# A change to a kernel

A Trainium2 kernel in raw Bass. Each change is traced through the code before it is run; then its result is given, and at the end why.

## The inputs

The reference program's inputs, by name, type and shape:

~~~text
L0_attn_hidden_states: float32 [2, 512, 512]
L0_attn_qkv_w: float32 [512, 1536]
L0_attn_qkv_b: float32 [1536]
L0_attn_out_w: float32 [512, 512]
L0_attn_out_b: float32 [512]
L0_ffn_W_gate: float32 [1376, 512]
L0_ffn_W_up: float32 [1376, 512]
L0_ffn_W_down: float32 [512, 1376]
L1_attn_Win: float32 [64, 512]
L1_attn_bin: float32 [64]
L1_attn_ln1_w: float32 [4, 64]
L1_attn_ln1_b: float32 [4, 64]
L1_attn_phz_re: float32 [4, 64]
L1_attn_phz_im: float32 [4, 64]
L1_attn_lc_re: float32 [4, 64]
L1_attn_lc_im: float32 [4, 64]
L1_attn_sc_lin: float32 [4, 64]
L1_attn_ln2_w: float32 [4, 64]
L1_attn_ln2_b: float32 [4, 64]
L1_attn_W1: float32 [4, 256, 64]
L1_attn_b1: float32 [4, 256]
L1_attn_W2: float32 [4, 64, 256]
L1_attn_b2: float32 [4, 64]
L1_attn_lnl_w: float32 [64]
L1_attn_lnl_b: float32 [64]
L1_attn_Wout: float32 [512, 64]
L1_attn_bout: float32 [512]
L1_ffn_w_gate: float32 [8, 170, 64]
L1_ffn_w_up: float32 [8, 170, 64]
L1_ffn_w_down: float32 [8, 64, 170]
~~~

## The kernel

This version passes the check below. Parts that the changes do not touch are left out, as marked.

~~~python
import numpy as np
import concourse.bass as bass
from concourse import mybir
f32 = mybir.dt.float32
f32r = mybir.dt.float32r
bf16 = mybir.dt.bfloat16
ALU = mybir.AluOpType
ACT = mybir.ActivationFunctionType
AX = mybir.AxisListType
P = 128
B, S, E, H = 2, 512, 512, 32
D = E // H
NT = S // P
KC = E // P
FC = 11
# ... lines 16 to 72 left out
def turn_order():
    at = {}
    for i in range(4):
        at["stack", 0, i] = len(at)
    for s in range(SLOTS):
        if ctx_in(s) is not None:
            at["ctx", ctx_in(s)] = len(at)
        if stack_in(s):
            at["stack", *stack_in(s)] = len(at)
        if turn_in(s):
            at["p", *turn_in(s)] = len(at)
        if s == NORM_TURN:
            for kc in range(KC):
                at["xn", kc] = len(at)
        if s == LAST_DOWN:
            for kc in range(KC):
                at["ctxf", kc] = len(at)
    return at
TURN = turn_order()
TURNS = len(TURN)
assert TURNS % 2 == 0
U_QKV, U_FFN, U_DOWN, U_OUT = 0, 12, 12 + 2 * FC, 12 + 3 * FC
# ... lines 95 to 100 stand in the diff
HCOLS = FC * P
SIGN = oct_signs()
LAYER = [("centre", 1), ("var", 3), ("rsT", 1), ("spread", 7), ("centre", 1), ("var", 3), ("rsT", 1), ("spread", 2),
# ... lines 104 to 146 left out
def program(nc, A, out):
    at = [0]
    def sb(name, shape, dt, offset=None):
        size = int(np.prod(shape[1:])) * (2 if dt == bf16 else 4)
        if offset is None:
            offset = at[0]
            at[0] += (size + 31) // 32 * 32
        return nc.alloc_sbuf_tensor_at(name, shape, dt, offset=BASE + offset)
    BASE = (nc.sbuf_base + 31) // 32 * 32
    ident = sb("ident", [P, P], f32)
    maskL = sb("maskL", [P, P], bf16)
    maskR = sb("maskR", [P, P], bf16)
    rope = sb("rope", [P, 4, NT, D], f32)
# ... lines 160 to 166 stand in the diff
    b1v = sb("b1v", [P, 2 * DEPTH], f32)
    hb1v = sb("hb1v", [P, 2 * DEPTH], f32)
    hln = sb("hln", [P, 8], f32)
    hscl = sb("hscl", [P, 4], f32)
# ... lines 171 to 176 left out
    X = sb("X", [P, NT, E], f32)
    o_xn = at[0]
    XNh = sb("XNh", [P, KC, S], f32r)
    XNl = sb("XNl", [P, KC, S], f32r)
    o_qk = at[0]
    QK = [sb(f"QK{t}", [P, GROUPS, NT, 64], f32) for t in range(2)]
    TS = [sb(f"TS{t}", [P, 16, 64], f32r) for t in range(2)]
    V = sb("V", [P, NT, H * 32], f32)
# ... lines 185 to 199 left out
    tb = sb("tb", [P, 512], f32)
# ... lines 201 to 212 left out
    rx = [sb(f"rx{n}", [P, E], f32, offset=o_h + 8192 + 2048 * n) for n in range(2)]
    r1 = [sb(f"r1{n}", [P, E], f32, offset=o_h + 12288 + 2048 * n) for n in range(2)]
# ... lines 215 to 219 left out
    CTh = sb("CTh", [P, KC, S], f32r, offset=o_p)
    CTl = sb("CTl", [P, KC, S], f32r, offset=o_p + 8192)
    wc = [sb(f"wc{w}", [P, FLAT], f32, offset=o_p + 2720 * w) for w in range(3)]
    wa = [sb(f"wa{w}", [P, FLAT], f32, offset=o_p + 2720 * (3 + w)) for w in range(3)]
    wp = [sb(f"wp{w}", [P, FLAT], f32r, offset=o_p + 2720 * (9 + w)) for w in range(3)]
    wm = [sb(f"wm{w}", [P, FLAT], f32r, offset=o_p + 2720 * (12 + w)) for w in range(3)]
# ... lines 226 to 233 left out
    TAB = [sb(f"TAB{n}", [P, 2, S], f32, offset=o_stack + 8192 + 4096 * n) for n in range(2)]
# ... lines 235 to 261 left out
    tr = [bank(f"tr{n}") for n in range(2)]
# ... lines 263 to 265 left out
    QKV_BANKS = [[fb[0], sc[0], sc[1], sc[2]], [fb[1], cx, tr[0], tr[1]]]
# ... lines 267 to 273 left out
    def sem(name):
        return nc.alloc_semaphore(name)
    const_in = sem("const_in")
# ... lines 277 to 285 left out
    unit_ready = sem("unit_ready")
    down_used = sem("down_used")
    ones_set = sem("ones_set")
# ... lines 289 to 293 left out
    turned = sem("turned")
    tr_free = [sem(f"tr_free{n}") for n in range(2)]
    xh_ready = sem("xh_ready")
    f_ready = sem("f_ready")
    f_free = sem("f_free")
    r1_ready = sem("r1_ready")
    r2_ready = sem("r2_ready")
    qk_ready = sem("qk_ready")
# ... lines 302 to 313 left out
    ct_hi = sem("ct_hi")
# ... lines 315 to 324 left out
    wp_ready = sem("wp_ready")
    tern_ready = sem("tern_ready")
    tern_stored = sem("tern_stored")
# ... lines 328 to 356 left out
    tz_ready = sem("tz_ready")
    z_ready = sem("z_ready")
    y2_ready = sem("y2_ready")
# ... lines 360 to 365 stand in the diff
    mz_ready = sem("mz_ready")
    mu_ready = sem("mu_ready")
    o1_ready = sem("o1_ready")
# ... lines 369 to 377 left out
    s1_ready = sem("s1_ready")
    s1_free = sem("s1_free")
    fin = sem("fin")
# ... lines 381 to 387 stand in the diff
             enumerate(((E, HCOLS), (E, HCOLS), (HCOLS, E)))]
    def block_of(w, i, k, rows, width):
        return (0 if SIGN[i, k] > 0 else P * FLAT) + (i ^ k) * rows * width
    def arrangement():
        out = []
        for w in (W_GATE, W_UP, W_DOWN):
            rows, width = (C1, H8) if w != W_DOWN else (H8, C1)
            pitch = OCT * width if w == W_DOWN else HCOLS
            for i in range(OCT):
                for k in range(0, OCT, 2):
                    o0, o1 = (block_of(w, i, k + x, rows, width) for x in range(2))
                    src = bass.AP(tensor=tern_d[w].tensor, offset=o0, ap=[[width, rows], [o1 - o0, 2], [1, width]])
                    dst = bass.AP(tensor=arr_d[w].tensor, offset=i * rows * pitch + k * width,
                                  ap=[[pitch, rows], [width, 2], [1, width]])
                    out.append((dst, src))
            if w == W_DOWN:
                out.append((arr_d[w][HID1:, :], A["zeros"].rearrange("(p n) -> p n", n=E)))
            else:
                out.append((arr_d[w][:, HID1:], A["zeros"].rearrange("(p n) -> p n", p=E)))
        return out
    ARRANGE = arrangement()
    def wide(ap, n):
# ... lines 410 to 416 stand in the diff
            return (qkv_used, 3 * (3 * b + u // KC) + u % KC + 1) if u % KC < KC - 1 else (f_ready, FU * b + u + 1)
        if u < U_DOWN:
            return f_ready, FU * b + 12 + u - U_FFN + 1
# ... lines 420 to 425 left out
    def copied(b, key):
        n = use(b, key)
        return tr_free[n % 2], n // 2 + 1
    def stacked(t, g):
        src = QK[t][:, g, :, :].rearrange("p t (h d) -> p (t h) d", d=D).unsqueeze(2).broadcast_to([P, 16, 2, D])
        dst = TS[t][:, :, :].rearrange("p n (a c d) -> p n a c d", a=2, c=2)
        return (src, dst[:, :, :, 0, :], dst[:, :, :, 1, :]) if t == 0 else (src, dst[:, :, 0, :, :], dst[:, :, 1, :, :])
    def norm_use(k, kc):
        return kc if k == 0 else use(k - 1, ("xn", kc)) if k <= B else KC + TURNS * B + kc
# ... lines 435 to 441 stand in the diff
            for t in range(NT):
                sp.dma_start(X[:, t, :], x_d[0, t]).then_inc(x_in[t], 16)
                if t == 0:
                    sp.dma_start(ident[:, :], A["ident"]).then_inc(ident_in, 16)
            copies = list(ARRANGE)
            for b in range(B):
                for u in range(UNITS):
                    n = b * UNITS + u
                    if n >= RAW:
# ... lines 451 to 458 stand in the diff
                            sp.dma_start(wc[w][:, :], A["tern_w"][w]).then_inc(wc_in, 16)
                        for dst, src in ((centre_m[:, :], A["centre"]), (seq_mean[:, :], A["seq_mean"]), (vec[:, :], A["vec"]),
                                         (b1v[:, :], A["b1v"])):
                            sp.dma_start(dst, src).then_inc(small_in, 16)
                    if b == 0 and U_FFN + 5 <= u < U_DOWN:
                        if u == U_FFN + 5:
                            sp.wait_ge(tern_stored, 96)
                        for _ in range(6):
                            if copies:
                                sp.dma_start(*copies.pop(0)).then_inc(arranged, 16)
                    if b == 1 and u == 8:
                        sp.wait_ge(comb, 2 * NT)
                        sp.dma_start(x2_d[0].rearrange("t p e -> p t e"), X[:, :, :]).then_inc(x2_stored, 16)
                    if b == 1 and u == U_FFN:
                        sp.wait_ge(x2_stored, 16)
                        for t in range(NT):
                            sp.dma_start(X[:, t, :], x_d[1, t]).then_inc(x_in[t], 16)
            assert not copies
            sp.wait_ge(arranged, 16 * len(ARRANGE))
            sp.wait_ge(out_used, KC * B)
            sp.dma_start(winR[:, :, :], A["win"]).then_inc(wout_in, 16)
            sp.wait_ge(comb, 2 * NT * B)
            sp.dma_start(X20[:, :, :], x2_d[0].rearrange("t p e -> p t e")).then_inc(x20_in, 16)
            down_rows = arr_d[W_DOWN].rearrange("(c p) e -> p c e", p=P)
            sp.dma_start(F32(TD[:, :TD_PART, :]), down_rows[:, :TD_PART, :]).then_inc(td_in[0], 16)
            sp.dma_start(F32(TD[:, TD_PART:, :]), down_rows[:, TD_PART:, :]).then_inc(td_in[1], 16)
            for t in range(B * NT):
                b, i = divmod(t, NT)
                sp.wait_ge(fin, t + 1)
                sp.dma_start(out[b, i], X2[b][:, i, :]).then_inc(out_stored, 16)
            sp.wait_ge(out_stored, 16 * B * NT)
        @block.gpsimd
        def _(pool):
            nc.gpsimd.memset(half[:, :], -0.5).then_inc(ones_set, 1)
            nc.gpsimd.memset(V[:, :, :], 1.0).then_inc(ones_set, 1)
            def split(n):
                if not hi_by_act(n):
# ... lines 496 to 498 left out
                    nc.gpsimd.tensor_scalar(Wh[n % SPLIT][:, :], raw[n % RAW][:, :], 1.0, 0.0, ALU.mult, ALU.add).then_inc(hi_done, 1)
                pool.wait_ge(hi_done, n + 1)
                nc.gpsimd.tensor_tensor(Wl[n % SPLIT][:, :], raw[n % RAW][:, :], F32(Wh[n % SPLIT][:, :]),
# ... lines 502 to 512 stand in the diff
            def stack(b, g):
                for t in range(2):
                    n = 2 * (GROUPS * b + g) + t
                    if n >= 2:
                        b0, g0 = divmod(GROUPS * b + g - 1, GROUPS)
                        pool.wait_ge(turned, use(b0, ("stack", g0, 2 * t + 1)) + 1)
                    src, hi, lo = stacked(t, g)
                    if g:
                        nc.gpsimd.tensor_scalar(hi, src, 1.0, 0.0, ALU.mult, ALU.add).then_inc(ts_hi, 1)
                    pool.wait_ge(ts_hi, n + 1)
                    nc.gpsimd.tensor_tensor(lo, src, F32(hi), ALU.subtract).then_inc(ts_ready, 1)
            def polar():
                mult, add, sub = ALU.mult, ALU.add, ALU.subtract
# ... lines 526 to 547 left out
                step(nc.gpsimd.tensor_tensor(t[4], t[4], t[8], add))
                nc.gpsimd.tensor_tensor(t[5], im, t[2], mult).then_inc(polar_ready, 1)
                pool.wait_ge(polar_ready, 1)
            def norm_rstd(k):
                pool.wait_ge(mv_ready, NT * (k + 1))
                nc.gpsimd.tensor_scalar(vep[:, :], mv[:, :, 1], EPS, 1.0, ALU.add, ALU.mult).then_inc(eps_added, 1)
                pool.wait_ge(eps_added, k + 1)
                nc.gpsimd.tensor_tensor(rstd[:, :], vep[:, :], half[:, 0:NT], ALU.pow).then_inc(rstd_ready, 1)
            pool.wait_ge(ones_set, 2)
            norm_rstd(0)
            for b in range(B):
                u0 = UNITS * b
                for n in range(0, 9 if b else 11):
# ... lines 561 to 567 stand in the diff
                stack(b, 0)
                done = U_FFN + HEAD_UNITS + 1
                for j in range(PAIRS):
# ... lines 571 to 582 left out
            mult, add, sub = ALU.mult, ALU.add, ALU.subtract
            def table_start(l):
                if l >= 2:
                    pool.wait_ge(h_ready1, 1 + 2 * (l - 2) + 1)
                nc.gpsimd.tensor_scalar(TAB[l % 2][:, :, 0], ph[:, 4:6, l], 1.0, 0.0, mult, add).then_inc(tab_step, 1)
            def table_double(l, e):
                m, T = 1 << e, TAB[l % 2]
                base = l * (1 + 4 * 9) + 1 + 4 * e
                pool.wait_ge(tab_step, base)
                nc.gpsimd.tensor_scalar(tabA[:, :, 0:m], T[:, :, 0:m], T[:, 0, m - 1:m], 1.0, mult, mult).then_inc(tab_step, 1)
                nc.gpsimd.tensor_scalar(tabB[:, :, 0:m], T[:, :, 0:m], T[:, 1, m - 1:m], 1.0, mult, mult).then_inc(tab_step, 1)
                pool.wait_ge(tab_step, base + 2)
                nc.gpsimd.tensor_tensor(T[:, 0, m:2 * m], tabA[:, 0, 0:m], tabB[:, 1, 0:m], sub).then_inc(tab_step, 1)
                nc.gpsimd.tensor_tensor(T[:, 1, m:2 * m], tabB[:, 0, 0:m], tabA[:, 1, 0:m], add).then_inc(tab_step, 1)
            pool.wait_ge(turned, use(B - 1, ("p", PAIRS - 1, 4)) + 1)
# ... lines 598 to 601 left out
            nc.gpsimd.tensor_scalar(winH[:, :, :], winR[:, :, :], 1.0, 0.0, mult, add).then_inc(win_hi, 1)
# ... lines 603 to 651 left out
        def _(pe):
            def turn(b, key, blocks):
                n = use(b, key)
                if n >= 2:
                    pe.wait_ge(tr_free[n % 2], n // 2)
                for c, src in enumerate(blocks):
                    m = nc.tensor.transpose(tr[n % 2][:, c * P:(c + 1) * P], src, ident[:, :])
                m.then_inc(turned, 1)
# ... lines 660 to 676 left out
            def norm_turn(k):
                pe.wait_ge(xn_ready, NT * (k + 1))
                for kc in range(KC):
                    n = norm_use(k, kc)
                    if n >= 2:
                        pe.wait_ge(tr_free[n % 2], n // 2)
                    for t in range(NT):
                        m = nc.tensor.transpose(tr[n % 2][:, t * P:(t + 1) * P], NORM[k][1][:, t, kc * P:(kc + 1) * P], ident[:, :])
                    m.then_inc(turned, 1)
            def ffn_triple(b, triple):
                w, kc = divmod(triple, KC)
# ... lines 688 to 694 stand in the diff
                if kc == KC - 1:
# ... lines 696 to 702 stand in the diff
                        if t == 0:
                            n0 = norm_use(b, kc)
                            pe.wait_ge(tr_free[n0 % 2], n0 // 2 + 1)
                        wh, wl = unit(b, U_QKV + 4 * t + kc)
                        if b == 0 and t == 0 and kc == KC - 2:
                            pe.wait_ge(ones_set, 2)
                            pe.wait_ge(asum_ready, 3)
                            nc.tensor.matmul(cx[:, 0:3], V[:, 0, 0:P], asum[:, :], start=True, stop=True).then_inc(tot_ready, 1)
                        for i in range(NT):
# ... lines 712 to 718 left out
                            elif kc == 0 and t == 2:
                                pe.wait_ge(f_free, f0 + i + 1)
                            c = slice(i * P, (i + 1) * P)
                            m = passes(QKV_BANKS[t % 2][i][:, :], XNh[:, kc, c], XNl[:, kc, c], wh[:, :], wl[:, :], kc == 0, kc == KC - 1)
                            if kc == KC - 1:
                                m.then_inc(f_ready, 1)
# ... lines 725 to 728 left out
                pe.wait_ge(f_free, f0 + 8)
                for i in range(4):
                    stack_turn(b, 0, i)
                for s in range(SLOTS):
                    if score_in(s):
                        j, i = score_in(s)
                        g, n = j // 2, 5 * PAIRS * b + s
# ... lines 736 to 742 stand in the diff
                        if n >= 3:
                            pe.wait_ge(s_free, n - 2)
                        q, k = QS[g % 2], KS[g % 2]
# ... lines 746 to 759 left out
                    if s == LAST_DOWN:
                        for kc in range(2):
                            turn(b, ("ctxf", kc), [CN[:, t, kc * P:(kc + 1) * P] for t in range(NT)])
                    if down_in(s) is not None:
                        f = down_in(s)
                        pe.wait_ge(hs_ready, FC * b + f + 1)
# ... lines 766 to 772 stand in the diff
                            m = passes(dn[t][:, :], hsh[f % 2][:, c], hsl[f % 2][:, c], wh[:, :], wl[:, :], f == 0, f == FC - 1)
                        m.then_inc(down_used, 1)
                    if s == LAST_DOWN:
                        for kc in range(2, KC):
                            turn(b, ("ctxf", kc), [CN[:, t, kc * P:(kc + 1) * P] for t in range(NT)])
# ... lines 778 to 781 left out
                    if pv_in(s) and pv_in(s)[1] < NT:
                        g, kt = pv_in(s)
                        gp = PAIRS * b + 2 * g
# ... lines 785 to 791 stand in the diff
                            c = t_col(h % 2, kt)
                            m = nc.tensor.matmul(cx[32 * h:32 * h + 32, kt * P:S], V[:, kt, (4 * g + h) * 32:(4 * g + h + 1) * 32],
                                                 PT[(gp + h // 2) % 3][:, c:c + S - kt * P], start=kt == 0, stop=kt == NT - 1,
# ... lines 795 to 799 left out
                for kc in range(KC):
                    pe.wait_ge(*copied(b, ("ctxf", kc)))
                    pe.wait_ge(unit_ready, UNITS * b + U_OUT + kc + 1)
                    wh, wl = unit(b, U_OUT + kc)
                    for x, i in enumerate(OUT_TILES):
                        if kc == 0 and x == 2:
                            pe.wait_ge(*copied(b, ("ctxf", KC - 2)))
                            pe.wait_ge(*copied(b, ("ctxf", KC - 1)))
# ... lines 808 to 813 left out
            def hidden_item(n, b, f, mm, halfway):
                u = 2 * (FC * b + f) + mm
                if halfway == 0:
# ... lines 817 to 828 left out
                    if f == 0 and mm == 0:
                        for x in range(2):
                            last = norm_use(B + b, 2 + x)
                            pe.wait_ge(tr_free[last % 2], last // 2 + 1)
# ... lines 833 to 927 left out
        def _(act):
            def copy_out(n, dst):
                act.wait_ge(turned, n + 1)
                return nc.scalar.activation(dst, tr[n % 2][:, :], ACT.Copy)
            def stack_out(b, g, i):
                t, p = divmod(i, 2)
                n = use(b, ("stack", g, i))
                copy_out(n, (QS, KS)[t][g % 2][:, p, :]).then_inc(tr_free[n % 2], 1)
            def load_rows(w, T, done, chunks):
                for kc in chunks:
                    act.dma_start(F32(T[:, kc, :]), arr_d[w][kc * P:(kc + 1) * P, :]).then_inc(done, 16)
# ... lines 939 to 942 left out
            def norm_hi(k):
                for kc in range(KC):
                    copy_out(norm_use(k, kc), NORM[k][2][0][:, kc, :]).then_inc(xh_ready, 1)
            def split_hi(n):
# ... lines 947 to 950 left out
                nc.scalar.activation(Wh[n % SPLIT][:, :], raw[n % RAW][:, :], ACT.Copy).then_inc(hi_done, 1)
            def ffn_tanh(b, w):
                if w % 2 == 0:
                    n = FC * b + w // 2
                    act.wait_ge(f_ready, FU * b + 12 + w + 1)
# ... lines 956 to 959 left out
                    nc.scalar.activation(tb[:, :], fb[0][:, :], ACT.Tanh, scale=0.5).then_inc(tanh_ready, 1)
            def stack_hi(b, t):
                act.wait_ge(qk_ready, 8 * (b + 1))
                n = 2 * GROUPS * b + t
                if b:
                    act.wait_ge(turned, use(b - 1, ("stack", GROUPS - 1, 2 * t + 1)) + 1)
                act.wait_ge(ts_hi, n)
                src, hi, _ = stacked(t, 0)
                nc.scalar.activation(hi, src, ACT.Copy).then_inc(ts_hi, 1)
# ... lines 969 to 972 left out
                split_hi(u)
            magnitudes()
# ... lines 975 to 987 stand in the diff
                for i in (0, 2):
                    stack_out(b, 0, i)
                if b == 0:
                    act.wait_ge(tern_stored, 96)
                for s in range(SLOTS):
                    if score_in(s):
                        j, i = score_in(s)
                        n = 5 * PAIRS * b + s
                        if i == 0 and j >= 2:
                            act.wait_ge(turned, use(b, ("p", j - 2, 4)) + 1)
                        act.wait_ge(m_ready, n + 1)
                        for x, (hh, qt, c) in enumerate(S_BANKS[i]):
                            w = P * (qt + 1)
                            e = nc.scalar.activation(PR[j % 2][:, hh, p_off(qt):p_off(qt) + w], sc[n % 3][:, c:c + w], ACT.Exp,
                                                     bias=nm[:, j % 2, S_COL[i] + x:S_COL[i] + x + 1], scale=-1.0)
# ... lines 1003 to 1007 left out
                    if down_in(s + 1) is not None:
# ... lines 1009 to 1012 left out
                        nc.scalar.activation(hsh[f % 2][:, :], HT[:, f, :], ACT.Copy).then_inc(hs_hi, 1)
# ... lines 1014 to 1016 left out
                    if turn_in(s) and turn_in(s)[1] in T_BY_ACT:
# ... lines 1018 to 1022 left out
                        copy_out(n, PT[gp % 3][:, 512 * i:512 * i + 512]).then_inc(tr_free[n % 2], 1)
                    if pv_in(s) and pv_in(s)[1] == NT:
                        g = pv_in(s)[0]
                        act.wait_ge(pv_done, GROUPS * b + g + 1)
                        if g:
                            act.wait_ge(turned, use(b, ("ctx", g - 1)) + 1)
                        nc.scalar.activation(CU[:, :], cx[:, :], ACT.Copy).then_inc(cu_ready, 1)
                    if s == 5 * PAIRS:
                        if b:
                            act.wait_ge(x2_stored, 16)
                        act.dma_start(XB[:, :, :], (x2_d[0] if b else x_d[1]).rearrange("t p e -> p t e")).then_inc(xb_in, 16)
                    if s == NORM_TURN:
                        norm_hi(b + 1)
                    if b == B - 1 and s == LAST_DOWN - 1:
                        load_rows(W_UP, TU, tu_in, range(KC - 1))
                        for dst, src in ((w1T[:, :, :], A["w1T"]), (w2T[:, :, :, :], A["w2T"]), (woT[:, :], A["woT"]),
                                         (sel[:, :, :], A["sel"]), (bout[:, :], A["bout"].partition_broadcast(P))):
# ... lines 1040 to 1046 stand in the diff
                        load_rows(W_GATE, TG, tg_in, range(KC))
                if b == B - 1:
                    act.wait_ge(turned, use(b, ("ctxf", KC - 1)) + 1)
# ... lines 1050 to 1053 left out
                for i in OUT_TILES:
                    nc.scalar.activation(gt[i][:, :], dn[i][:, :], ACT.Tanh, scale=0.25).then_inc(dtanh, 1)
# ... lines 1056 to 1061 left out
            for step in STEPS1:
                kind = step[0]
                if kind == "item":
                    _, n, it = step
                    if it[0] == "hid" and it[3] == 0 and it[4] == 1:
# ... lines 1067 to 1073 left out
                        nc.scalar.activation(t1[f % 2][:, :], HB[2 * n1 % 4][:, :], ACT.Tanh, scale=scales[:, 0:1]).then_inc(t1_ready, 1)
                    nxt = items1()[n + AHEAD] if n + AHEAD < len(items1()) else None
                    if nxt and nxt[0] == "down":
# ... lines 1077 to 1081 left out
                        nc.scalar.activation(hsH[d % HS][:, :], H1[:, f, 256 * pr:256 * pr + 256], ACT.Copy).then_inc(hs1_hi, 1)
                    if it[0] == "down" and it[3] == FC - 1:
                        _, b, pr, f = it
                        act.wait_ge(d1_used, down_number(b, pr, f) + 1)
                        for t in range(2):
# ... lines 1087 to 1090 left out
                            nc.scalar.activation(t1[t][:, :], dn1[pr][t][:, :], ACT.Tanh, scale=scales[:, 1:2]).then_inc(d1_tanh, 1)
# ... lines 1092 to 1122 left out
        def _(dve):
            def minus_hi(n, dst, hi):
                nc.vector.tensor_tensor(dst, tr[n % 2][:, :], F32(hi), ALU.subtract).then_inc(tr_free[n % 2], 1)
            def stack_out(b, g, i):
                t, p = divmod(i, 2)
                n = use(b, ("stack", g, i))
                dve.wait_ge(turned, n + 1)
                nc.vector.tensor_copy((QS, KS)[t][g % 2][:, p, :], tr[n % 2][:, :]).then_inc(tr_free[n % 2], 1)
# ... lines 1131 to 1142 left out
            def norm_rows(k):
                dve.wait_ge(mv_ready, NT * (k + 1))
                dve.wait_ge(rstd_ready, k + 1)
                for t in range(NT):
                    nc.vector.tensor_scalar(NORM[k][1][:, t, :], NORM[k][0][:, t, :], mv[:, t, 0:1], rstd[:, t:t + 1],
                                            ALU.subtract, ALU.mult).then_inc(xn_ready, 1)
# ... lines 1149 to 1152 left out
            def ffn_out(b, w):
                n = FC * b + w // 2
                dve.wait_ge(f_ready, FU * b + 12 + w + 1)
                if w % 2 == 0:
# ... lines 1157 to 1159 left out
                    nc.vector.scalar_tensor_tensor(out=ab[:, :], in0=tb[:, :], scalar=1.0, in1=fb[0][:, :],
                                                   op0=ALU.add, op1=ALU.mult).then_inc(f_free, 1)
                else:
                    dve.wait_ge(*hidden(b, w - 1))
                    nc.vector.tensor_tensor(HT[:, w // 2, :], ab[:, :], fb[1][:, :], ALU.mult)\
                        .then_inc(f_free, 1)
            def qk_bias(b, t, i):
                n, r = 4 * t + i, 8 * b + 4 * t + i
                dve.wait_ge(f_ready, FU * b + n + 1)
                if r >= 2:
                    dve.wait_ge(r1_ready, r - 1)
                    dve.wait_ge(r2_ready, 2 * (r - 1))
                nc.vector.tensor_tensor(rx[r % 2][:, :], QKV_BANKS[t][i][:, :], qkv_bias[:, t * E:(t + 1) * E], ALU.add)\
# ... lines 1173 to 1179 stand in the diff
                y4 = r2[:, :].rearrange("p (h c d) -> p h c d", c=2, d=D // 2)
# ... lines 1181 to 1186 stand in the diff
                dve.wait_ge(r1_ready, r + 1)
                nc.vector.tensor_tensor(QK[t][:, :, i, :], r1[r % 2][:, :].rearrange("p (g c) -> p g c", c=64),
                                        r2[:, :].rearrange("p (g c) -> p g c", c=64), ALU.add).then_inc(qk_ready, 1)
# ... lines 1190 to 1196 stand in the diff
                if b == 0:
                    dve.wait_ge(tot_ready, 1)
                    mean = 1.0 / (OCT * H8 * C1)
# ... lines 1200 to 1206 left out
                    for w in range(3):
                        nc.vector.tensor_scalar(wa[w][:, :], wc[w][:, :], theta[:, 0, w:w + 1], None, ALU.is_gt).then_inc(tern_a, 1)
                        dve.wait_ge(tern_a, w + 1)
                        nc.vector.scalar_tensor_tensor(out=wm[w][:, :], in0=wc[w][:, :], scalar=theta[:, 1, w:w + 1], in1=wa[w][:, :],
                                                       op0=ALU.is_lt, op1=ALU.subtract).then_inc(tern_ready, 1)
                for t in range(2):
                    qk_bias(b, t, 0)
                    for i in range(NT):
                        qk_turned_part(b, t, i)
# ... lines 1216 to 1228 stand in the diff
                    stack_out(b, 0, i)
                for s in range(SLOTS):
                    if score_in(s):
# ... lines 1232 to 1238 left out
                        else:
                            for x, (hh, qt, c) in enumerate(S_BANKS[i]):
# ... lines 1241 to 1243 left out
                    if ctx_in(s) is not None:
                        g = ctx_in(s)
                        n = use(b, ("ctx", g))
                        dve.wait_ge(turned, n + 1)
# ... lines 1248 to 1250 left out
                        nc.vector.reciprocal(rinv[:, :], c3[:, :, D]).then_inc(rinv_ready, 1)
                        dve.wait_ge(rinv_ready, GROUPS * b + g + 1)
                        nc.vector.tensor_tensor(CN[:, :, g * 64:(g + 1) * 64].rearrange("p t (h d) -> p t h d", d=D),
                                                c3[:, :, 0:D].rearrange("p (t h) d -> p t h d", t=NT),
                                                rinv[:, :].rearrange("p (t h) -> p t h", t=NT).unsqueeze(3).broadcast_to([P, NT, 4, D]),
                                                ALU.mult).then_inc(tr_free[n % 2], 1)
# ... lines 1257 to 1260 left out
                    if down_in(s + 1) is not None:
                        f = down_in(s + 1)
                        dve.wait_ge(hs_hi, FC * b + f + 1)
                        nc.vector.tensor_tensor(hsl[f % 2][:, :], HT[:, f, :], F32(hsh[f % 2][:, :]), ALU.subtract).then_inc(hs_ready, 1)
                    if turn_in(s) and turn_in(s)[1] not in T_BY_ACT:
                        j, i = turn_in(s)
                        gp = PAIRS * b + j
                        if i == 1 and gp == 0:
                            dve.wait_ge(tern_stored, 96)
                        if i == 1 and gp >= 3:
                            dve.wait_ge(pv_done, (gp - 3) // 2 + 1)
                        n = use(b, ("p", j, i))
                        dve.wait_ge(turned, n + 1)
                        nc.vector.tensor_copy(PT[gp % 3][:, 512 * i:512 * i + 512], tr[n % 2][:, :])\
                            .then_inc(tr_free[n % 2], 1)
# ... lines 1276 to 1278 left out
                        norm_rows(b + 1)
                    if s == NORM_TURN:
                        norm_lo(b + 1)
# ... lines 1282 to 1288 stand in the diff
                    n = NT * b + x
                    dve.wait_ge(dtanh, n + 1)
                    nc.vector.scalar_tensor_tensor(out=ga[i][:, :], in0=gt[i][:, :], scalar=1.0, in1=dn[i][:, :],
                                                   op0=ALU.add, op1=ALU.mult).then_inc(ab_ready, 1)
                for x, i in enumerate(OUT_TILES):
# ... lines 1294 to 1296 left out
                for x, i in enumerate(OUT_TILES):
                    n = NT * b + x
                    dve.wait_ge(bias_step, 2 * NT * b + x + 1)
                    nc.vector.scalar_tensor_tensor(out=X[:, i, :], in0=gt[i][:, :], scalar=0.25, in1=X[:, i, :],
                                                   op0=ALU.mult, op1=ALU.add).then_inc(bias_step, 1)
                for x, i in enumerate(OUT_TILES):
                    dve.wait_ge(*((o_ready, (NT - 1) * b + x + 1) if x < NT - 1 else (out_used, KC * (b + 1))))
                    nc.vector.tensor_tensor(ga[i][:, :], ga[i][:, :], ob[x][:, :], ALU.mult).then_inc(comb, 1)
                for x, i in enumerate(OUT_TILES):
                    dve.wait_ge(comb, 2 * NT * b + x + 1)
                    dve.wait_ge(bias_step, 2 * NT * b + NT + x + 1)
                    nc.vector.scalar_tensor_tensor(out=X[:, i, :], in0=ga[i][:, :], scalar=0.25, in1=X[:, i, :],
                                                   op0=ALU.mult, op1=ALU.add).then_inc(comb, 1)
# ... lines 1310 to 1321 left out
            def normed(q):
                dve.wait_ge(rb_ready, q + 1)
                dve.wait_ge(ds_ready, q + 1)
                nc.vector.tensor_tensor(y_[:, :], dS[:, :], tr[0][:, :], ALU.mult).then_inc(y_ready, 1)
# ... lines 1326 to 1434 left out
S_COL = [0, 1, 3, 5, 6]
V_BIN, V_LN1, V_RE, V_IM, V_LRE, V_LIM, V_SCL, V_LN2, V_B2, V_LNL, NVEC = 0, 1, 9, 13, 17, 21, 25, 29, 37, 41, 43
def constants():
# ... lines 1438 to 1442 left out
    scale = np.float32(-0.25)
    rope = np.stack([c2 * scale, s2 * scale, c2, s2])
    rope = np.ascontiguousarray(rope.reshape(4, NT, P, D).transpose(2, 0, 1, 3))
# ... lines 1446 to 1454 left out
def layout(inputs):
# ... lines 1456 to 1459 left out
        for kc in range(KC):
# ... lines 1461 to 1473 left out
    v4 = [g[k].T for k in ("ln1_w", "ln1_b", "phz_re", "phz_im", "lc_re", "lc_im", "sc_lin", "ln2_w", "ln2_b", "b2")]
    vec = np.concatenate([g["bin"][:, None], *v4, g["lnl_w"][:, None], g["lnl_b"][:, None]], 1)
    win = np.zeros((P, KC, 192), np.float32)
    win[:, :, 64:128] = g["Win"].T.reshape(KC, P, C1).transpose(1, 0, 2)
    block1 = {
        "vec": np.concatenate([vec, vec], 0),
        "b1v": np.ascontiguousarray(g["b1"].reshape(DEPTH, 2, P).transpose(2, 0, 1).reshape(P, 2 * DEPTH)),
        "win": win,
        "w1T": np.concatenate([g["W1"].transpose(2, 0, 1)] * 2, 0),
        "w2T": np.ascontiguousarray(g["W2"].transpose(2, 0, 1).reshape(2, P, DEPTH, C1).transpose(1, 2, 0, 3)),
        "woT": np.concatenate([g["Wout"].T] * 2, 0),
        "bout": g["bout"],
        "tern_w": np.stack([np.asarray(inputs["L1_ffn_" + k]).transpose(0, 2, 1).reshape(P, FLAT) for k in ("w_gate", "w_up", "w_down")]),
    }
# ... lines 1488 to 1494 stand in the diff
    from concourse.bass_utils import run_bass_kernel_spmd
    nc = bacc.Bacc("TRN2", target_bir_lowering=False, num_devices=1)
    arrays = {name: np.ascontiguousarray(a) for name, a in {**layout(inputs), **constants()}.items()}
    A = {name: nc.dram_tensor(name, a.shape, mybir.dt.from_np(a.dtype), kind="ExternalInput").ap() for name, a in arrays.items()}
    out = nc.dram_tensor("out", (B, NT, P, E), f32, kind="ExternalOutput").ap()
    program(nc, A, out)
    r = run_bass_kernel_spmd(nc, [arrays], core_ids=[0])
    return r.results[0]["out"].reshape(B, S, E)
~~~

## The check

Each version is built for the chip and then run in the instruction-level simulator with its race detector on. The run must end, and the outputs must be finite and agree with the reference within bounds. A version can fail by a data race, a semaphore race, a deadlock, NaN or inf, wrong values, a read of memory that it has not written, or a refusal by the build. The simulator fills memory that was never written with NaN and refuses most reads of bytes that still belong to an earlier tile.

## Change 1, to the kernel above

~~~diff
--- before.py
+++ after.py
@@ -95,6 +95,7 @@
 UNITS = U_OUT + KC
 HI_BY_ACT = U_FFN + 4
 ROPE_SPLITS = [[[11], [12], [13], [14], [], [], [], []], [[9], [10], [11], [12], [13], [14], [], []]]
+COS_BY_DVE = ()
 RAW, SPLIT = 4, 5
 W_GATE, W_UP, W_DOWN = range(3)
 FLAT = OCT * H8 * C1 // P
@@ -160,7 +161,9 @@
     centre_m = sb("centre_m", [P, P], f32)
     seq_mean = sb("seq_mean", [P, B], f32)
     o_bias = at[0]
-    qkv_bias = sb("qkv_bias", [P, 3 * E], f32)
+    qkv_bias = sb("qkv_bias", [P, 2 * E], f32)
+    v_bias = sb("v_bias", [P, KC], f32)
+    at[0] += E * 4 - 32
     out_bias = sb("out_bias", [P, E], f32)
     half = sb("half", [P, 8], f32)
     vec = sb("vec", [P, NVEC], f32)
@@ -360,6 +363,7 @@
     conv_step = sem("conv_step")
     im_ready = sem("im_ready")
     v_ready = sem("v_ready")
+    v_written = sem("v_written")
     yn_ready = sem("yn_ready")
     m_ready1 = sem("m_ready1")
     mt_ready = sem("mt_ready")
@@ -381,7 +385,7 @@
     pre_ready = sem("pre_ready")
     bias1 = sem("bias1")
     scale_ready = sem("scale_ready")
-    x_d, w_d, qkvb_d, outb_d = A["x"], A["w0"], A["qkv_b"], A["out_b"]
+    x_d, w_d, outb_d = A["x"], A["w0"], A["out_b"]
     x2_d = nc.dram_tensor("x2_scratch", (B, NT, P, E), f32, kind="Internal").ap()
     tern_d = [nc.dram_tensor(f"tern{w}", (2, P * FLAT), f32, kind="Internal").ap() for w in range(3)]
     arr_d = [nc.dram_tensor(f"arranged{w}", shape, f32, kind="Internal").ap() for w, shape in
@@ -410,7 +414,7 @@
         return ap.unsqueeze(1).broadcast_to([P, n, ap.shape[-1]])
     def F32(t):
         return t.bitcast(f32)
-    FU = 12 + 2 * FC
+    FU, FV = 12 + 2 * FC, 8 + 2 * FC
     def unit_free(n):
         b, u = divmod(n, UNITS)
         if u < U_FFN:
@@ -435,7 +439,7 @@
     def use(b, key):
         return KC + TURNS * b + TURN[key]
     def hidden(b, w):
-        return f_free, FU * b + 12 + w + 1
+        return f_free, FV * b + 8 + w + 1
     with nc.Block() as block:
         @block.sync
         def _(sp):
@@ -451,8 +455,8 @@
                         sp.wait_ge(unit_ready, n - RAW + 1)
                     sp.dma_start(raw[n % RAW][:, :], w_d[u]).then_inc(raw_in[n % RAW], 16)
                     if b == 0 and u == RAW - 1:
-                        sp.dma_start(qkv_bias[:, :], qkvb_d.partition_broadcast(P)).then_inc(const_in, 16)
-                        for dst, src in ((rope[:, :, :, :], A["rope"]), (tb[:, 0:2 * P], A["mask"]),
+                        sp.dma_start(qkv_bias[:, :], A["qk_bias"].partition_broadcast(P)).then_inc(const_in, 16)
+                        for dst, src in ((rope[:, :, :, :], A["rope"]), (tb[:, 0:2 * P], A["mask"]), (v_bias[:, :], A["v_bias"]),
                                          (out_bias[:, :], outb_d.partition_broadcast(P))):
                             sp.dma_start(dst, src).then_inc(const_in, 16)
                         for w in range(3):
@@ -502,11 +506,11 @@
                                         ALU.subtract).then_inc(unit_ready, 1)
             def rope_cos(b, t, i):
                 r = 8 * b + 4 * t + i
-                pool.wait_ge(f_free, FU * b + 4 * t + i + 1)
+                pool.wait_ge(f_free, FV * b + 4 * t + i + 1)
                 if r >= 2:
                     pool.wait_ge(qk_ready, r - 1)
                 if r == 0:
-                    pool.wait_ge(const_in, 64)
+                    pool.wait_ge(const_in, 80)
                 nc.gpsimd.tensor_tensor(r1[r % 2][:, :].rearrange("p (h d) -> p h d", d=D),
                                         rx[r % 2][:, :].rearrange("p (h d) -> p h d", d=D),
                                         wide(rope[:, 2 * t, i, :], H), ALU.mult).then_inc(r1_ready, 1)
@@ -561,7 +565,8 @@
                     split(u0 + n)
                 for t in range(2):
                     for i in range(NT):
-                        rope_cos(b, t, i)
+                        if i not in COS_BY_DVE:
+                            rope_cos(b, t, i)
                         for n in ROPE_SPLITS[b][4 * t + i]:
                             split(u0 + n)
                 pool.wait_ge(qk_ready, 8 * (b + 1))
@@ -688,7 +693,7 @@
                 if kc == 0:
                     pe.wait_ge(unit_ready, UNITS * b + U_FFN + w + 1)
                     if w != 1:
-                        pe.wait_ge(f_free, FU * b + (12 + w - 1 if w else 9))
+                        pe.wait_ge(*((f_free, FV * b + 8 + w - 1) if w else (v_written, NT * b + 1)))
                 wh, wl = unit(b, U_FFN + w)
                 c = slice(kc * P, (kc + 1) * P)
                 m = passes(fb[w % 2][:, :], wh[:, c], wl[:, c], XNh[:, kc, :], XNl[:, kc, :], kc == 0, kc == KC - 1)
@@ -696,7 +701,7 @@
                     m.then_inc(f_ready, 1)
             norm_turn(0)
             for b in range(B):
-                f0 = FU * b
+                f0 = FV * b
                 for t in range(3):
                     for kc in range(KC):
                         pe.wait_ge(unit_ready, UNITS * b + U_QKV + 4 * t + kc + 1)
@@ -736,7 +741,7 @@
                         if n == 0:
                             pe.wait_ge(mask_ready, 2)
                         if s == 0:
-                            pe.wait_ge(f_free, f0 + 12)
+                            pe.wait_ge(v_written, NT * (b + 1))
                         if i == 0:
                             for x in range(4):
                                 pe.wait_ge(*copied(b, ("stack", g, x)))
@@ -766,7 +771,7 @@
                         pe.wait_ge(unit_ready, UNITS * b + U_DOWN + f + 1)
                         if f == 0:
                             pe.wait_ge(s_free, 5 * PAIRS * (b + 1))
-                            pe.wait_ge(f_free, f0 + FU)
+                            pe.wait_ge(f_free, f0 + FV)
                         wh, wl = unit(b, U_DOWN + f)
                         for t in range(NT):
                             c = slice(t * P, (t + 1) * P)
@@ -785,7 +790,7 @@
                         if kt == 0:
                             for x in range(5):
                                 pe.wait_ge(*copied(b, ("p", 2 * g + 1, x)))
-                            pe.wait_ge(f_free, f0 + 12)
+                            pe.wait_ge(v_written, NT * (b + 1))
                             if GROUPS * b + g:
                                 pe.wait_ge(cu_ready, GROUPS * b + g)
                         for h in range(4):
@@ -975,13 +980,19 @@
             for b in range(B):
                 for u in range(5 if b else RAW, HI_BY_ACT):
                     split_hi(UNITS * b + u)
-                if b == 0:
-                    for w in range(3):
-                        act.wait_ge(tern_ready, w + 1)
-                        nc.scalar.activation(wp[w][:, :], F32(wm[w][:, :]), ACT.Copy, scale=-1.0).then_inc(wp_ready, 1)
-                        act.wait_ge(wp_ready, w + 1)
-                        for x, src in enumerate((wp[w], wm[w])):
-                            act.dma_start(tern_d[w][x].rearrange("(p n) -> p n", p=P), F32(src[:, :])).then_inc(tern_stored, 16)
+                    if b == 0 and u == 10:
+                        for w in range(3):
+                            act.wait_ge(tern_ready, w + 1)
+                            nc.scalar.activation(wp[w][:, :], F32(wm[w][:, :]), ACT.Copy, scale=-1.0).then_inc(wp_ready, 1)
+                            act.wait_ge(wp_ready, w + 1)
+                            for x, src in enumerate((wp[w], wm[w])):
+                                act.dma_start(tern_d[w][x].rearrange("(p n) -> p n", p=P), F32(src[:, :])).then_inc(tern_stored, 16)
+                for i in range(NT):
+                    act.wait_ge(f_ready, FU * b + 9 + i)
+                    if b == 0 and i == 0:
+                        act.wait_ge(ones_set, 2)
+                    nc.scalar.activation(V[:, i, :].rearrange("p (h c) -> p h c", c=32)[:, :, 0:D],
+                                         QKV_BANKS[0][i][:, :].rearrange("p (h d) -> p h d", d=D), ACT.Copy).then_inc(v_written, 1)
                 for t in range(2):
                     stack_hi(b, t)
                 ffn_tanh(b, 0)
@@ -1040,7 +1051,9 @@
                             act.dma_start(dst, src).then_inc(small1_in, 16)
                     if s == LAST_DOWN:
                         for kc in range(KC):
-                            copy_out(use(b, ("ctxf", kc)), CTh[:, kc, :]).then_inc(ct_hi, 1)
+                            n = use(b, ("ctxf", kc))
+                            act.wait_ge(turned, n + 1)
+                            nc.scalar.activation(CTh[:, kc, :], tr[n % 2][:, :], ACT.Identity, bias=v_bias[:, kc:kc + 1]).then_inc(ct_hi, 1)
                     if b == B - 1 and s == 5 * PAIRS:
                         act.wait_ge(*copied(b, ("stack", GROUPS - 1, 3)))
                         act.wait_ge(arranged, 16 * len(ARRANGE))
@@ -1173,7 +1186,7 @@
                     .then_inc(f_free, 1)
             def qk_turned_part(b, t, i):
                 r = 8 * b + 4 * t + i
-                dve.wait_ge(f_free, FU * b + 4 * t + i + 1)
+                dve.wait_ge(f_free, FV * b + 4 * t + i + 1)
                 if r:
                     dve.wait_ge(qk_ready, r)
                 x4 = rx[r % 2][:, :].rearrange("p (h c d) -> p h c d", c=2, d=D // 2)
@@ -1181,6 +1194,12 @@
                 for c in range(2):
                     nc.vector.tensor_tensor(y4[:, :, c, :], x4[:, :, 1 - c, :],
                                             wide(rope[:, 2 * t + 1, i, c * 8:c * 8 + 8], H), ALU.mult).then_inc(r2_ready, 1)
+                if i in COS_BY_DVE:
+                    if r >= 2:
+                        dve.wait_ge(qk_ready, r - 1)
+                    nc.vector.tensor_tensor(r1[r % 2][:, :].rearrange("p (h d) -> p h d", d=D),
+                                            rx[r % 2][:, :].rearrange("p (h d) -> p h d", d=D),
+                                            wide(rope[:, 2 * t, i, :], H), ALU.mult).then_inc(r1_ready, 1)
             def qk_add(b, t, i):
                 r = 8 * b + 4 * t + i
                 dve.wait_ge(r2_ready, 2 * (r + 1))
@@ -1190,7 +1209,7 @@
             norm_stats(0)
             norm_rows(0)
             norm_lo(0)
-            dve.wait_ge(const_in, 64)
+            dve.wait_ge(const_in, 80)
             nc.vector.tensor_copy(maskL[:, :], tb[:, 0:P]).then_inc(mask_ready, 1)
             nc.vector.tensor_copy(maskR[:, :], tb[:, P:2 * P]).then_inc(mask_ready, 1)
             for b in range(B):
@@ -1216,13 +1235,6 @@
                         if i + 1 < NT:
                             qk_bias(b, t, i + 1)
                         qk_add(b, t, i)
-                for i in range(NT):
-                    dve.wait_ge(f_ready, FU * b + 9 + i)
-                    if b == 0 and i == 0:
-                        dve.wait_ge(ones_set, 2)
-                    nc.vector.tensor_tensor(V[:, i, :].rearrange("p (h c) -> p h c", c=32)[:, :, 0:D],
-                                            QKV_BANKS[0][i][:, :].rearrange("p (h d) -> p h d", d=D),
-                                            qkv_bias[:, 2 * E:3 * E].rearrange("p (h d) -> p h d", d=D), ALU.add).then_inc(f_free, 1)
                 ffn_out(b, 0)
                 ffn_out(b, 1)
                 for i in (1, 3):
@@ -1282,7 +1294,9 @@
                     if s == LAST_DOWN:
                         for kc in range(KC):
                             dve.wait_ge(ct_hi, KC * b + kc + 1)
-                            minus_hi(use(b, ("ctxf", kc)), CTl[:, kc, :], CTh[:, kc, :])
+                            n = use(b, ("ctxf", kc))
+                            nc.vector.scalar_tensor_tensor(out=CTl[:, kc, :], in0=tr[n % 2][:, :], scalar=v_bias[:, kc:kc + 1],
+                                                           in1=F32(CTh[:, kc, :]), op0=ALU.add, op1=ALU.subtract).then_inc(tr_free[n % 2], 1)
                 for t in range(NT):
                     dve.wait_ge(x_in[t], 16 * (b + 1))
                 for x, i in enumerate(OUT_TILES):
@@ -1488,7 +1502,9 @@
     return {
         **block1,
         "x": np.ascontiguousarray(x), "w0": units,
-        "qkv_b": np.asarray(inputs["L0_attn_qkv_b"]), "out_b": np.asarray(inputs["L0_attn_out_b"]),
+        "qk_bias": np.asarray(inputs["L0_attn_qkv_b"])[:2 * E],
+        "v_bias": np.ascontiguousarray(np.asarray(inputs["L0_attn_qkv_b"])[2 * E:].reshape(KC, P).T),
+        "out_b": np.asarray(inputs["L0_attn_out_b"]),
     }
 def kernel(**inputs):
     import concourse.bacc as bacc
~~~

### Trace

1. The hunks in order.
- `COS_BY_DVE = ()` is added.
- `qkv_bias` shrinks to `2 * E`; `v_bias` [P, KC] and a pad are added.
- Semaphore `v_written` is added; `qkvb_d` goes.
- `FV = 8 + 2 * FC` is added, and `f_free` counts use FV in `hidden`, `rope_cos`, PE's `f0` and `qk_turned_part`.
- SP loads `qk_bias` and `v_bias`; `const_in` waits become 80.
- PE waits on V move to `v_written`.
- ACT runs the ternary block at `u == 10`, and writes V from `QKV_BANKS[0]`.
- CTh becomes Identity plus bias, and CTl a `scalar_tensor_tensor`.
- DVE gains a guarded cosine branch and loses its V loop.
- `layout` returns `qk_bias` and `v_bias`.

2. Space. `qkv_bias` was 3·512·4 = 6144 bytes. Now it is 4096, plus `v_bias` 4·4 = 16 rounded to 32, plus a pad of 2048 − 32 = 2016. The sum is 6144, so `out_bias` and everything after it keep their offsets.

3. Constants. `const_in` receives `qkv_bias`, rope, mask, `v_bias` and `out_bias`: 5·16 = 80. Both printed waits ask for 80, the full total, so all five have landed. DRAM sides: `qk_bias` has 1024 elements broadcast into [P, 1024]; `v_bias` is `reshape(KC, P).T`, so element [p, kc] is the bias of column kc·128 + p.

4. `f_free` totals. Remaining increments per batch are 8 from `qk_bias` and 22 from `ffn_out`: 30 = FV. For w=2 PE waits FV·b + 9, which is the increment of `ffn_out(b, 0)`, the last reader of `fb[0]`; right. The last, w=21, waits 8+20 = 28, the end of w=19. `hidden(b, w)` gives 8+w+1, the increment of w itself. The first down waits f0+30: all of the batch. For t=2, `f0 + i + 1` is still the i-th t=0 bias read. In batch 1 f0 = 30, consistent. `f_ready` is still incremented 12+22 = 34 times by PE, so its FU stays right, including `9 + i` for V.

5. Does every bank that V is read from stay protected? `QKV_BANKS[0]` is fb[0], sc[0], sc[1], sc[2]. The FFN w=0 write to fb[0] waits `(v_written, NT * b + 1)`: 1, then 5, the i=0 copy. Scores at s=0 wait `NT * (b + 1)`: 4, then 8, all copies. w=1 goes to fb[1], read in `qk_bias` t=1, and PE has passed `f0 + 8` or waits on it through the stack turns where those come first. The line placing `ffn_triple` calls is left out, and this bank's rule did not change. ACT reads a bank only after its `f_ready`, which is on the finishing matmul.

6. V bytes in SBUF. Pool's memset to 1.0 comes first; ACT waits `ones_set` 2 before its first write. The columns from D up to 32 keep 1.0 for the row sum. PE's `tot_ready` matmul reads `V[:, 0, 0:P]` at t=0, and the f_ready=9 increment belongs to a later matmul; the Trainium skill says matmuls complete in program order, so the overwrite is ordered. In batch 1 V is overwritten after batch 0's products: ACT itself waited `pv_done, GROUPS * b + g + 1` up to the last group. Readers in batch 1 wait `v_written` 8.

7. Can the earlier ternary block stall for ever? ACT reaches it after `split_hi(10)`. That needs slot 10 % 5 = 0, last held by unit 5, freed by PE at t=1, kc=1. `tern_ready` comes from DVE before its first `qk_bias`, and needs `tot_ready`, which PE raises at t=0, kc=2 after `asum_ready`; `magnitudes()` stands before this ACT loop. None of these needs split 11 or later. The block's own stores are queued on ACT as before, and later users still wait `tern_stored` 96.

8. Can V on ACT form a cycle? V waits f_ready 9..12, so PE must finish t=2 with units 8 to 11. ACT has made highs up to 15 by then. `split_hi(15)` needs unit 10 used, at t=2, kc=2, before V. Pool in batch 0 does cos(0), split 11, cos(1), split 12, cos(2), split 13. Split 13 needs unit 8's slot, so PE t=2 kc=0, so `f_free` 4: `qk_bias` i=3 needs `r1_ready` 2, already given by cos(1). In batch 1 units 9, 10, 11 follow cos(0), cos(1), cos(2); the same argument holds. DVE's rotary work needs no V. Pool's `stack` waits for ACT's `stack_hi`, which follows V and needs only `qk_ready`. No cycle.

9. Waits lost with the DVE loop: f_ready 9..12 and `ones_set`. DVE next waits f_ready 13 in `ffn_out`, which is later than 12. `ones_set` guarded V alone there. The mask bytes in `tb` were copied by DVE before any `qk_bias`; ACT's tanh follows `stack_hi`, which waits `qk_ready` 8, so that order survives.

10. Is the bias correct after the attention? Each context row is divided by its own sum of probabilities, so adding the bias to normalised context equals adding it to V. After the transpose, partitions are columns of chunk kc, matching `v_bias[:, kc:kc + 1]`. CTh = round(tr + bias); CTl = (tr + bias) − CTh. The softmax argument makes this exact up to rounding.

11. Operands. Identity with a [P,1] fp32 bias from PSUM is an ordinary ACTIVATE. The DVE instruction has one PSUM tensor, one SBUF tensor, and a pointer scalar at the same start partition. ACT and DVE share the tr bank, but DVE waits `ct_hi` first and only DVE increments `tr_free`. ACT's read of `v_bias` follows DVE's wait on 80 through `qk_ready`.

12. Does anything land on `v_bias` before LAST_DOWN of batch 1? `o_bias` names an overlay whose buffers are in left-out lines. The old third slice was last read in the V phase; the new one is read later. ACT issues the `w1T` group at LAST_DOWN − 1, and its addresses are not printed. The `winR` load waits `out_used`, after these reads. This stays open, and no printed line shows an overlap.

13. `COS_BY_DVE` is empty, so Pool does every cosine and the DVE branch never runs.

14. Weighing. Counts, banks, order and algebra agree in the printed lines. The riskiest new access is ACT's write of V and its bank read, closed by `(v_written, NT * b + 1)` for fb[0], `pe.wait_ge(v_written, NT * (b + 1))` and `act.wait_ge(pv_done, ...)`. The remaining doubt is the `o_bias` overlay, whose failure would be a race. The forecast is a pass.

Verdict before the run: it passes the check (chance of passing: 79 in 100).

### Result

The version failed with a data race.

~~~text
PsumBankConflict: PSUM bank conflict (core 0): PE WRITE(fb1) and the earlier DVE READ(fb1) both use PSUM bank 7, partitions 0-31, and nothing orders them: the earlier instruction is DVE instruction #46 and engine PE is only synchronized with DVE instructions through #41.
Prior Instruction I-8166 : DVE TensorTensor wait:S[r2_ready]>=6 out=[dt.float32@rx0_117_set:[[512, 128], [1, 512]]] in=[dt.float32@fb1_set:[[512, 128], [1, 512]], dt.float32@qkv_bias_55_set+512:[[1024, 128], [1, 512]]] op=AluOpType.add  update:S[f_free]++1
Current Instruction I-1656 :  PE Matmult wait:S[unit_ready]>=14 out=[dt.float32@fb1_set:[[512, 128], [1, 512]]] in=[dt.float32r@XNh_71_set:[[2048, 128], [1, 512]], dt.float32r@Wh3_97_set:[[512, 128], [1, 128]]] start_tensor_calc=True stop_tensor_calc=False tile_size=(128, 128) tile_position=(0, 0) 
~~~

## Trying a fix

The message sets a PE matmul into `fb[1]` against a DVE read of it. PE's `unit_ready` 14 is `ffn_triple` with b=0, w=1. DVE's `r2_ready` 6 is 2·(r − 1) with r=4, so `qk_bias(0, 1, 0)`, the fifth `f_free`. In `ffn_triple`, w=1 waits for no reader, because w=0 used to wait `f_free` 9: eight bias reads and one V write. The change makes w=0 wait `v_written`, which ACT raises and which orders no t=1 bias read. The t=2 wait stops at `f_free` 4, and `f0 + 8` stands after the first triples, likely placed just before it. A repair must order w=1 after `f_free` 5 or more. Without the `if w != 1` exception the expression gives `FV * b + 8` there. No other printed wait shows the slip.

~~~diff
--- before.py
+++ after.py
@@ -693,6 +693,5 @@
                 if kc == 0:
                     pe.wait_ge(unit_ready, UNITS * b + U_FFN + w + 1)
-                    if w != 1:
-                        pe.wait_ge(*((f_free, FV * b + 8 + w - 1) if w else (v_written, NT * b + 1)))
+                    pe.wait_ge(*((f_free, FV * b + 8 + w - 1) if w else (v_written, NT * b + 1)))
                 wh, wl = unit(b, U_FFN + w)
                 c = slice(kc * P, (kc + 1) * P)
~~~

For w=1 PE now waits `f_free` 8, then 38, which follows every bias read of the batch, including the one of `fb[1]`. The eighth count needs only rotary work and splits whose slots PE frees by t=2, and w=0 formerly waited for a later count, so no cycle should arise. No total changes. The remaining risk is `v_bias`, read at LAST_DOWN inside the `o_bias` region, which a left-out overlay may overwrite earlier. A pass is likelier. Chance of passing: 77 in 100.

The patched version failed with a data race.

~~~text
RaceCondition: Single-core race (core 0)
READ(v_bias_56) without proper synchronization with prior op WRITE(sel_164) that updates small1_in to 64, but this READ only waited on small1_in >= 0. The prior op is SDMA packets on HWDGE queue of Activation (qActDynamicHW) engines 0,1,2,3,4,5,6,7 (#18 on engine 0).
Prior Instruction I-7708 : ACT DMACopy out=[dt.float32@sel_164_set:[[512, 8], [1, 512]]] in=[dt.float32@sel_set:[[512, 8], [1, 512]]] queue=qActDynamicHW mode=Copy oob_is_err=True cce_op=AluOpType.bypass single_packet=False ant_dge_precooked=True  update:S[small1_in]+=16
Current Instruction I-7715 : ACT Activation wait:S[turned]>=257 out=[dt.float32r@CTh_134_set:[[2048, 128], [1, 512]]] in=[dt.float32@tr0_set:[[512, 128], [1, 512]], dt.float32@v_bias_56_set:[[4, 128], [1, 1]], 1, 0] func=ActivationFunctionType.Identity  update:S[ct_hi]++1
~~~

### A second try, on top of the first

The first fault is gone: no conflict over `fb1` shows, and one that it hid appears, the doubt that step 12 left open. ACT's CTh activation (`turned` 257) reads `v_bias` after the DMA into `sel`, one of the loads that ACT issues at LAST_DOWN − 1. `sel` likely overlays the third 2048-byte slice after `o_bias`, where the change put `v_bias`. That slice was formerly last read in the V phase; now it must last until CTh and CTl of batch 1. Waiting on `small1_in` would only order a read of lost biases. A repair must give `v_bias` bytes outside the region. `seq_mean` uses 8 of its 32 bytes, so 16 more fit there. The pad becomes 2048, so every later offset stays.

~~~diff
--- before.py
+++ after.py
@@ -160,9 +160,9 @@
     rope = sb("rope", [P, 4, NT, D], f32)
     centre_m = sb("centre_m", [P, P], f32)
-    seq_mean = sb("seq_mean", [P, B], f32)
+    seq_kept = sb("seq_mean", [P, B + KC], f32)
+    seq_mean, v_bias = seq_kept[:, 0:B], seq_kept[:, B:B + KC]
     o_bias = at[0]
     qkv_bias = sb("qkv_bias", [P, 2 * E], f32)
-    v_bias = sb("v_bias", [P, KC], f32)
-    at[0] += E * 4 - 32
+    at[0] += E * 4
     out_bias = sb("out_bias", [P, E], f32)
     half = sb("half", [P, 8], f32)
~~~

`seq_kept` takes 24 bytes, rounded to the same 32, and 4096 + 2048 is again 6144, so no offset moves. `sel` no longer meets `v_bias`, and `const_in` 80 still orders the load through `qk_ready`. The two views are slices whose columns do not meet, and printed lines already slice such slices. The risks are a left-out use of `seq_mean` that needs the tensor itself, and another fault later in the run. A pass is likelier. Chance of passing: 82 in 100.

The patched version passed the check.

The pass confirms that both faults are gone in the simulator; the patched version was not run on a chip. Both patches cure, and the new bytes keep the change whole. The first orders more than needed, since `FV * b + 5` would do: w=1 is held behind three more bias reads; its "needs only" omits `dve.wait_ge(tot_ready, 1)` in batch 0. The second try's "A repair must" is too strong: the load of `sel` could instead be held until CTh and CTl have read the biases, a repair that was not run. That `sel` fills the third slice is a guess at left-out lines; the clash itself is the message's.

## Why change 1 failed

The deciding rule, from the messages and the code: a wait moved to another engine's counter no longer covers the old engine's earlier reads, unless the new increment is itself ordered after them. For the second fault: a value whose last read moves later needs bytes that nothing overwrites between its load and that read; a wait at the read cannot bring it back, so, for example, the bytes move or the overwrite is held until after the read.

A chip is exposed to the first too: the Trainium skill's PSUM page says a TensorE write meeting a VectorE read in one bank and quadrant raises `PSUM_COLLISION`, with wrong data likely. Whether they meet in time is not run.

The trace in hindsight. Step 5 went wrong: "PE has passed `f0 + 8` or waits on it through the stack turns where those come first ... this bank's rule did not change." It did change, because w=1's rule was w=0's old wait. Step 9 listed the waits lost on DVE but not the order that PE lost. Step 8's "needs only `qk_ready`" leaves out the waits of `stack_hi` on `ts_hi` and, in batch 1, on `turned`; these count earlier work, so they add no cycle. Step 14 repeats the error: order did not agree in the printed lines, and the `o_bias` overlay was not the only remaining doubt.

The first message places w=1 before `f0 + 8`: past that wait PE would be synchronized with the fifth `f_free`. The printed code agrees, if `stack_turn`, whose body is left out, waits as `turn` does. `stack_out(b, 0, 1)` on DVE follows `ffn_out(b, 1)`, which waits `f_ready` 14 in batch 0. The turn for i=3 has n = 7 and needs `tr_free[1]` at 3, which includes that copy. So w=1 after the stack-turn loop would deadlock, and `f0 + 8` stands directly ahead of that loop.

Step 4's counts hold, but it tested the PE waits of w=2 and 21, step 5 tested w=0, and neither traced a wait for w=1. Step 12's doubt about `v_bias` under `o_bias` was real: it became the second fault. Step 2's offsets hold, but equal sizes say nothing of how long the bytes must last.

To carry over. When a wait moves from one engine's semaphore to another's, list every earlier read the old count covered, including those of later writes that have no wait of their own, such as the branch exempted by `if w != 1`. When a value is read later than before, check what is written over its bytes in between.
